# Software-pipelined first layer-norm and projection stage, with the input-row load split and the first adjacency panel's transposes moved into that stage

A Trainium2 kernel in raw Bass, reviewed for correctness before it was run.

## The reference

~~~python
import numpy as np
import jax
import jax.numpy as jnp
def _softmax(x, axis=-1):
    return jax.nn.softmax(x, axis=axis)
def _gelu(x):
    return jax.nn.gelu(x, approximate=True)
def _silu(x):
    return jax.nn.silu(x)
def _sigmoid(x):
    return jax.nn.sigmoid(x)
def _layernorm(x, axis=-1, eps=1e-05):
    m = jnp.mean(x, axis=axis, keepdims=True)
    v = jnp.var(x, axis=axis, keepdims=True)
    return (x - m) / jnp.sqrt(v + eps)
def _scatter_add(tgt, idx, src, axis=0):
    return tgt.at[idx].add(src)
def _segment_sum(src, seg, n):
    return jax.ops.segment_sum(src, seg, n)
kernel_name = 'mk_adj_preln_d4_adj_r2_d4a346'
def setup_inputs(seed: int=0):
    np.random.seed(seed)
    _w = jnp.asarray
    def _rec_inputs():
        import jax
        import jax.numpy as jnp
        _gk = jax.random.key(seed)
        x = -0.000929 + 1 * jax.random.normal(jax.random.fold_in(_gk, 1), (4096, 128), jnp.float32)
        _a = jax.random.bernoulli(jax.random.fold_in(_gk, 2), 0.00390625, (4096, 4096))
        _a = jnp.logical_or(_a, jnp.eye(4096, dtype=bool))
        _af = _a.astype(jnp.float32)
        adj = _af
        return (x, adj)
    x, adj = _rec_inputs()
    def _L0_gnn_setup():
        import jax, jax.numpy as jnp
        import numpy as np
        N = 4096
        F_IN = 128
        F_OUT = 128
        BLOCK = 64
        def _graph_pool(out, adj):
            neg = jnp.asarray(jnp.finfo(out.dtype).min, out.dtype)
            def body(_, adj_blk):
                masked = jnp.where(adj_blk[:, :, None] != 0, out[None, :, :], neg)
                return (None, jnp.max(masked, axis=1))
            _, blocks = jax.lax.scan(body, None, adj.reshape(N // BLOCK, BLOCK, N))
            return blocks.reshape(N, out.shape[-1])
        key = jax.random.key(seed)
        k_in, k_adj, k_w, k_b = jax.random.split(key, 4)
        x = jax.random.normal(k_in, (N, F_IN), dtype=jnp.float32)
        adj = (jax.random.uniform(k_adj, (N, N)) < 0.01).astype(jnp.float32)
        adj = adj.at[jnp.arange(N), jnp.arange(N)].set(1.0)
        stdv = 1.0 / np.sqrt(F_OUT)
        weight = jax.random.uniform(k_w, (F_IN, F_OUT), minval=-stdv, maxval=stdv, dtype=jnp.float32)
        bias = jax.random.uniform(k_b, (F_OUT,), minval=-stdv, maxval=stdv, dtype=jnp.float32)
        return {'input': x, 'adj': adj, 'weight': weight, 'bias': bias}
    _L0_gnn_all = _L0_gnn_setup()
    _L0_gnn_in = {k: v for k, v in _L0_gnn_all.items() if k in ('weight', 'bias')}
    del _L0_gnn_all
    def _L1_gnn_setup():
        import jax, jax.numpy as jnp
        import numpy as np
        N = 8192
        F_IN = 128
        F_OUT = 128
        key = jax.random.key(seed)
        k1, k2, k3 = jax.random.split(key, 3)
        x = jax.random.normal(k1, (N, F_IN), dtype=jnp.float32)
        adj = jax.random.uniform(k2, (N, N), dtype=jnp.float32)
        stdv = 1.0 / np.sqrt(F_OUT)
        w = jax.random.uniform(k3, (2 * F_IN, F_OUT), dtype=jnp.float32, minval=-stdv, maxval=stdv)
        return {'input': x, 'adj': adj, 'weight': w}
    _L1_gnn_all = _L1_gnn_setup()
    _L1_gnn_in = {k: v for k, v in _L1_gnn_all.items() if k in ('weight',)}
    del _L1_gnn_all
    def _L2_gnn_setup():
        import jax, jax.numpy as jnp
        import numpy as np
        EPS = 1e-05
        MIN_NORM = 1e-15
        def _norm(x):
            return jnp.maximum(jnp.linalg.norm(x, axis=-1, keepdims=True), MIN_NORM)
        def _artanh(x):
            return jnp.arctanh(jnp.clip(x, -1.0 + EPS, 1.0 - EPS))
        def expmap0(u):
            un = _norm(u)
            return jnp.tanh(un) * u / un
        def logmap0(y):
            yn = _norm(y)
            return _artanh(yn) * y / yn
        def mobius_matvec(W, x):
            mx = x @ W
            xn = _norm(x)
            mxn = _norm(mx)
            res = jnp.tanh(mxn / xn * _artanh(xn)) * mx / mxn
            zero = jnp.all(mx == 0.0, axis=-1, keepdims=True)
            return jnp.where(zero, 0.0, res)
        def mobius_scalar_mul(r, x):
            xn = _norm(x)
            return jnp.tanh(r * _artanh(xn)) * x / xn
        def _clamp_abs(x, eps=1e-10):
            return jnp.where(x >= 0.0, jnp.maximum(x, eps), jnp.minimum(x, -eps))
        key = jax.random.key(seed)
        k1, k2, k3 = jax.random.split(key, 3)
        N, D_IN, D_OUT = (4096, 128, 128)
        AVG_DEG = 64.0
        v = 0.1 * jax.random.normal(k1, (N, D_IN), dtype=jnp.float32)
        X = expmap0(v)
        mask = (jax.random.uniform(k2, (N, N)) < AVG_DEG / N).astype(jnp.float32)
        mask = mask + jnp.eye(N, dtype=jnp.float32)
        A_hat = mask / mask.sum(-1, keepdims=True)
        W = jax.random.uniform(k3, (D_IN, D_OUT), dtype=jnp.float32)
        return {'X': X, 'A_hat': A_hat, 'W': W}
    _L2_gnn_all = _L2_gnn_setup()
    _L2_gnn_in = {k: v for k, v in _L2_gnn_all.items() if k in ('W',)}
    del _L2_gnn_all
    def _L3_gnn_setup():
        import jax, jax.numpy as jnp
        import numpy as np
        def _lap_mul(A, x):
            d = 1.0 / jnp.sqrt(jnp.sum(A, axis=-1))
            return d[:, None] * (A @ (d[:, None] * x))
        key = jax.random.key(seed)
        k1, k2, k3, k4, k5, k6 = jax.random.split(key, 6)
        N, D_IN, D_OUT = (2048, 128, 128)
        x = jax.random.normal(k1, (N, D_IN), dtype=jnp.float32)
        A = jax.random.uniform(k2, (N, N), dtype=jnp.float32)
        s1 = 1.0 / np.sqrt(D_IN)
        W1 = jax.random.uniform(k3, (D_IN, D_OUT), minval=-s1, maxval=s1, dtype=jnp.float32)
        b1 = jax.random.uniform(k4, (D_OUT,), minval=-s1, maxval=s1, dtype=jnp.float32)
        W2 = jax.random.uniform(k5, (D_IN, D_OUT), minval=-s1, maxval=s1, dtype=jnp.float32)
        b2 = jax.random.uniform(k6, (D_OUT,), minval=-s1, maxval=s1, dtype=jnp.float32)
        return {'x': x, 'A': A, 'W1': W1, 'b1': b1, 'W2': W2, 'b2': b2, 'sigma': 1, 'k': 4}
    _L3_gnn_all = _L3_gnn_setup()
    _L3_gnn_in = {k: v for k, v in _L3_gnn_all.items() if k in ('W1', 'b1', 'W2', 'b2')}
    del _L3_gnn_all
    return {'x': x, 'adj': adj, 'L0_gnn_weight': _L0_gnn_in['weight'], 'L0_gnn_bias': _L0_gnn_in['bias'], 'L1_gnn_weight': _L1_gnn_in['weight'], 'L2_gnn_W': _L2_gnn_in['W'], 'L3_gnn_W1': _L3_gnn_in['W1'], 'L3_gnn_b1': _L3_gnn_in['b1'], 'L3_gnn_W2': _L3_gnn_in['W2'], 'L3_gnn_b2': _L3_gnn_in['b2']}
def reference(x, adj, L0_gnn_weight, L0_gnn_bias, L1_gnn_weight, L2_gnn_W, L3_gnn_W1, L3_gnn_b1, L3_gnn_W2, L3_gnn_b2):
    import jax
    import jax.numpy as jnp
    def _L0_gnn_ref(input, adj, weight, bias):
        import jax, jax.numpy as jnp
        import numpy as np
        N = 4096
        F_IN = 128
        F_OUT = 128
        BLOCK = 64
        def _graph_pool(out, adj):
            neg = jnp.asarray(jnp.finfo(out.dtype).min, out.dtype)
            def body(_, adj_blk):
                masked = jnp.where(adj_blk[:, :, None] != 0, out[None, :, :], neg)
                return (None, jnp.max(masked, axis=1))
            _, blocks = jax.lax.scan(body, None, adj.reshape(N // BLOCK, BLOCK, N))
            return blocks.reshape(N, out.shape[-1])
        h = input @ weight
        out = jnp.maximum(adj @ h + bias, 0.0)
        return _graph_pool(out, adj)
    def _L1_gnn_ref(input, adj, weight):
        import jax, jax.numpy as jnp
        import numpy as np
        N = 8192
        F_IN = 128
        F_OUT = 128
        support = adj @ input
        h = jnp.concatenate([input, support], axis=1)
        return h @ weight
    def _L2_gnn_ref(X, A_hat, W):
        import jax, jax.numpy as jnp
        import numpy as np
        EPS = 1e-05
        MIN_NORM = 1e-15
        def _norm(x):
            return jnp.maximum(jnp.linalg.norm(x, axis=-1, keepdims=True), MIN_NORM)
        def _artanh(x):
            return jnp.arctanh(jnp.clip(x, -1.0 + EPS, 1.0 - EPS))
        def expmap0(u):
            un = _norm(u)
            return jnp.tanh(un) * u / un
        def logmap0(y):
            yn = _norm(y)
            return _artanh(yn) * y / yn
        def mobius_matvec(W, x):
            mx = x @ W
            xn = _norm(x)
            mxn = _norm(mx)
            res = jnp.tanh(mxn / xn * _artanh(xn)) * mx / mxn
            zero = jnp.all(mx == 0.0, axis=-1, keepdims=True)
            return jnp.where(zero, 0.0, res)
        def mobius_scalar_mul(r, x):
            xn = _norm(x)
            return jnp.tanh(r * _artanh(xn)) * x / xn
        def _clamp_abs(x, eps=1e-10):
            return jnp.where(x >= 0.0, jnp.maximum(x, eps), jnp.minimum(x, -eps))
        XW = mobius_matvec(W, X)
        sq = jnp.sum(XW * XW, axis=-1, keepdims=True)
        gamma = 2.0 / jnp.maximum(1.0 - sq, EPS)
        nominator = A_hat @ (gamma * XW)
        denominator = _clamp_abs(A_hat @ (gamma - 1.0))
        two_mean = nominator / denominator
        m = mobius_scalar_mul(0.5, two_mean)
        r = A_hat.sum(-1, keepdims=True)
        AXW = mobius_scalar_mul(r, m)
        return expmap0(jax.nn.relu(logmap0(AXW)))
    def _L3_gnn_ref(x, A, W1, b1, W2, b2, sigma, k):
        import jax, jax.numpy as jnp
        import numpy as np
        def _lap_mul(A, x):
            d = 1.0 / jnp.sqrt(jnp.sum(A, axis=-1))
            return d[:, None] * (A @ (d[:, None] * x))
        z = _lap_mul(A, x) @ W1 + b1
        z = jax.nn.leaky_relu(z, negative_slope=0.1)
        sq = jnp.sum(z * z, axis=-1)
        d2 = sq[:, None] + sq[None, :] - 2.0 * (z @ z.T)
        d2 = jnp.maximum(d2, 0.0)
        S = jnp.sqrt(d2 + 1e-10)
        S = jnp.exp(-S / (2.0 * sigma))
        order = jnp.argsort(-S, axis=-1)
        ranks = jnp.argsort(order, axis=-1)
        S = jnp.where(ranks < k, S, 0.0)
        A2 = S + A
        out = _lap_mul(A2, x) @ W2 + b2
        return out
    h = jnp.maximum(_layernorm(x, axis=-1), 0.0)
    x = x + _L0_gnn_ref(h, adj, L0_gnn_weight, L0_gnn_bias)
    h = jnp.maximum(_layernorm(x, axis=-1), 0.0)
    x = x + _L1_gnn_ref(h, adj, L1_gnn_weight)
    h = jnp.maximum(_layernorm(x, axis=-1), 0.0)
    x = x + _L2_gnn_ref(h, adj, L2_gnn_W)
    h = jnp.maximum(_layernorm(x, axis=-1), 0.0)
    x = x + _L3_gnn_ref(h, adj, L3_gnn_W1, L3_gnn_b1, L3_gnn_W2, L3_gnn_b2, 1, 4)
    return x
_drawn_inputs = setup_inputs
def setup_inputs(seed=0):
    import zlib
    import numpy as np
    out = dict(_drawn_inputs(seed))
    spreads = {}
    factors = {'L0_gnn_bias': 5.577,
     'L2_gnn_W': 8.0,
     'L3_gnn_W1': 8.0,
     'L3_gnn_b1': 8.0,
     'L3_gnn_b2': 8.0}
    for name, (base, spread) in spreads.items():
        noise = np.random.default_rng([zlib.crc32(name.encode()), seed]).standard_normal(out[name].shape)
        drawn = base * np.exp(spread * noise) if base else spread * noise
        out[name] = jnp.asarray(drawn.astype(out[name].dtype))
    for name, factor in factors.items():
        out[name] = (out[name] * factor).astype(out[name].dtype)
    return out
~~~

## The kernel before

This version passed the check below.

Parts that the change does not touch are left out, as marked.

~~~python
import numpy as np
import concourse.bass as bass
from concourse import mybir
from contextlib import ExitStack
F32, BF16, F8, I32, U32 = (mybir.dt.float32, mybir.dt.bfloat16, mybir.dt.float8e4, mybir.dt.int32,
                           mybir.dt.uint32)
F32R = mybir.dt.float32r
ALU = mybir.AluOpType
ACT = mybir.ActivationFunctionType
AX = mybir.AxisListType.X
ts, ds = bass.ts, bass.ds
P = 128
G = 4
LN_EPS = 1e-5
BALL_EPS = 1e-5
MIN_NORM = 1e-15
MIN_DENOMINATOR = 1e-10
DISTANCE_EPS = 1e-10
SLOPE = 0.1
TOP = 4
LIST = 16
MAIN = 5
AHEAD = 6
SLOTS = 16
OVER = LIST - MAIN
FIRSTS = 8
BASE = 9
SELF = 7
BLANKS = 1024
RING = 4
ON_POOL = (1, 4, 7)
ON_ACT = (0, 2, 3, 5, 6)
MORE = (10, 11, 12, 13, 14, 16)
FLT_MAX = float(np.finfo(np.float32).max)
BALL_CLIP = float(np.float32(1.0) - np.float32(BALL_EPS))
ARTANH_CLIP = float(0.5 * np.log((1.0 + BALL_CLIP) / (1.0 - BALL_CLIP)))
def program(nc, x, adj, w0, b0, w1, w2, w31, b31, w32, b32, out):
    N, F = x.shape
    NT = N // P
    NG = NT // G
    FE = F + 1
    FW = 3 * FE
    BPB = 512 // P
    ctx = ExitStack()
    with ctx:
        def sb(name, shape, dt):
            return ctx.enter_context(nc.sbuf_tensor(name, shape, dt))
        def sem(name):
            return ctx.enter_context(nc.semaphore(name))
        adjT_dram = nc.dram_tensor("adjT_panels", (NT, P, NT * P // 2), BF16).ap()
        feat_dram = nc.dram_tensor("pool_features", (N + BLANKS, F), F32).ap()
        over_dram = nc.dram_tensor("overflow_maxima", (N + BLANKS, F), F32).ap()
        g2_dram = nc.dram_tensor("last_features", (N, F), F32).ap()
        X = sb("X", [P, NT, F], F32)
        with ExitStack() as shared:
            spare = shared.enter_context(nc.sbuf_tensor("partsA", [P, NT * FW], BF16))
# ... lines 57 to 61 left out
        with ExitStack() as shared:
            rows = shared.enter_context(nc.sbuf_tensor("rows", [P, 2, N], F32))
# ... lines 64 to 72 left out
        with ExitStack() as shared:
            gath = shared.enter_context(nc.sbuf_tensor("gath", [P, 2, LIST + 8, F], F32))
# ... lines 75 to 96 left out
        W = {k: sb(k, [P, F], F32) for k in ("W0", "W1a", "W1b", "W2", "W31", "W32")}
        B = {k: sb(k, [P, F], F32) for k in ("b0", "b31", "b32")}
# ... lines 99 to 117 left out
        IDX = sb("IDX", [P, NT, LIST], I32)
# ... lines 119 to 127 left out
        DEG = sb("DEG", [P, NT], F32)
        FOUND = sb("FOUND", [P, NT], F32)
# ... lines 130 to 132 left out
        LISTN = sb("LISTN", [P, NT], F32)
# ... lines 134 to 138 left out
        NOROW = sb("NOROW", [P, NT], F32)
        DSTD = sb("DSTD", [P, NT], F32)
        DINV = sb("DINV", [P, NT], F32)
# ... lines 142 to 146 left out
        SQ = sb("SQ", [P, NT], F32)
# ... lines 148 to 152 left out
        SQT = first[:, :, :, :].bitcast(BF16).rearrange("p a b i -> p (a b i)")
        d2, d2c, dist, simil = (sb(k, [P, G, TOP], F32) for k in ("d2", "d2_floored", "dist", "simil"))
        ssum, sdeg, sstd, sinv = (sb(k, [P, G], F32) for k in ("sim_sum", "second_degree", "second_std", "second_inv"))
        at = 4 * P + 4 * G * F
        TI, S = (spare[:, at + k * 2 * NT * TOP:at + (k + 1) * 2 * NT * TOP].bitcast(dt)
                     .rearrange("p (t k) -> p t k", k=TOP) for k, dt in ((0, I32), (1, F32)))
        at += 6 * NT * TOP
        top_v, top_i = (spare[:, at + k * 16 * G:at + (k + 1) * 16 * G].bitcast(dt)
                        .rearrange("p (q k) -> p q k", k=8) for k, dt in ((0, F32), (1, U32)))
        zs = spare[:, 0:4 * P].bitcast(F32).rearrange("p (r c) -> p r c", r=2)
        fin = spare[:, 4 * P:4 * P + 4 * G * F].bitcast(F32).rearrange("p (r q f) -> p r q f", r=2, q=G)
        D2INV = sb("D2INV", [P, NT], F32)
        own_code = D2INV
        sg = sb("sg", [P, G, TOP], F32)
        ring = [ring3[:, k, :, :] for k in range(RING - 1)] + [ring1[:, :, :]]
        piece = panel[:, :, :, :].rearrange("p q b i -> p (q b i)").rearrange("p (c q n) -> p c q n", c=NG, q=G)
        bank = [ctx.enter_context(nc.psum_tensor(f"bank{i}", [P, 512], F32)) for i in range(8)]
        psT, psW = bank[6], bank[7]
        pool_bank = [bank[0], bank[1], bank[4], bank[5]]
        psV = psT
        tri_bank = [bank[2], bank[3]]
        over_ps = psW[:, 2 * P:2 * P + NG * (OVER + 1)]
        first_slot = first[:, :, :, :].rearrange("p a b i -> p (a b i)").rearrange("p (s n) -> p s n", s=SLOTS)
        sq_junk = bank[4][:, :].rearrange("p (q f) -> p q f", q=G)
        s_loaded = sem("inputs_loaded")
        s_first_rows = sem("first_rows_loaded")
        s_w0 = sem("first_weights_loaded")
        s_cleared = sem("floor_and_slots_cleared")
        s_blank = sem("blank_rows_stored")
        s_const = sem("constants_ready")
        s_x = sem("x_group_ready")
        s_stats = sem("stats_ready")
        s_mv = sem("mean_var_ready")
        s_std = sem("std_ready")
        s_rstd = sem("rstd_ready")
        s_norm = sem("norm_ready")
        s_hTp = sem("hT_in_psum")
        s_hT = sem("hT_ready")
        s_hw = sem("hw_in_psum")
# ... lines 192 to 300 left out
        WIDTH = {0: FE, 2: F, 3: FE, 4: F, 5: F}
        ISTEPS_OF_LIST = 11
        LSTEPS = 6
        SPLIT_OF_PREP = {0: 0, 1: 2, 2: 3, 3: 4}
        THIRD = {0: 0, 1: 1, 2: 2, 3: 3, 5: 4}
        FIRST_PAIR = ([(0, c) for c in range(6)] + [(1, c) for c in range(6)]
# ... lines 307 to 330 left out
        def grp(t, g):
            return t[:, ds(g * G, G)]
        def turns(eng, body, first=0):
            body(first, True)
            with eng.Fori(first + 1, NG) as g:
                body(g, False)
        @block.sync
        def _(sp):
            loads = [(W["W1a"], w1[0:F, :]), (W["W1b"], w1[F:2 * F, :]), (W["W2"], w2),
                     (W["W31"], w31), (W["W32"], w32)]
            xr = x.rearrange("(t p) f -> p t f", p=P)
            sp.dma_start(X[:, 0:G, :], xr[:, 0:G, :]).then_inc(s_first_rows, 16)
            sp.dma_start(W["W0"][:, :], w0).then_inc(s_w0, 16)
            sp.dma_start(X[:, G:NT, :], xr[:, G:NT, :]).then_inc(s_loaded, 16)
            for t, a in loads:
                sp.dma_start(t[:, :], a).then_inc(s_loaded, 16)
            for k, a in (("b0", b0), ("b31", b31), ("b32", b32)):
                sp.dma_start(B[k][:, :], a.partition_broadcast(P)).then_inc(s_loaded, 16)
            def load_rows(g, q, peeled):
                t = g * G + q
                for h in range(2):
                    if not (peeled and q < 2):
                        sp.wait_ge(s_tr, 4 * (t - 2) + 2 * (h + 1))
                    sp.dma_start(rows[:, q % 2, h * (N // 2):(h + 1) * (N // 2)],
                                 adj[ts(t, P), h * (N // 2):(h + 1) * (N // 2)]).then_inc(s_rows[q % 2][h], 16)
            def store_panel(g, q):
                t = g * G + q
                sp.wait_ge(s_panel, 4 * (t + 1) + 2)
                sp.dma_start(adjT_dram[ds(t, 1), :, :].rearrange("a p n -> p (a n)"),
                             panel[:, q, :, :].rearrange("p b i -> p (b i)").bitcast(BF16)).then_inc(s_stored[q], 16)
            def turn(g, peeled):
                for q in range(G):
# ... lines 363 to 386 left out
            with sp.If(short > 0):
                with sp.Fori(0, NT) as t:
                    with sp.Fori(0, N // 64) as c:
                        m = t * (N // 64) + c
                        sp.wait_ge(s_gen_used, m + 1)
                        sp.dma_start(general_mask[:, :], adj[ts(t, P), ts(c, 64)]).then_inc(s_gen_m, 16)
                        sp.dma_start(rows[:, :, :].rearrange("p a n -> p (a n)"),
# ... lines 394 to 432 left out
        def _(pe):
            pe.wait_ge(s_const, 8)
            pe.wait_ge(s_w0, 16)
            def aux_transposes(s, g, to=psT):
                pe.wait_ge(s_norm, g + s * NG + 1)
                if s:
                    pe.wait_ge(s_side, 1 + (g if s == 1 else NG if s == 2 else g + NG))
                for q in range(G):
                    i = pe.transpose(to[:, q * P:(q + 1) * P], hn[:, q, :], ident[:, :])
                i.then_inc(s_hTp, 1)
            def aux_products(s, g, to=(psW, psV)):
                pe.wait_ge(s_hT, g + s * NG + 1)
                pe.wait_ge(s_gsc, g + SPLIT_OF_PREP[s] * NG + 1)
                ws = {0: ["W0"], 1: ["W1b", "W1a"], 2: ["W2"], 3: ["W31", "W32"]}[s]
                for w, o in zip(ws, to):
                    for q in range(G):
                        i = pe.matmul(o[:, q * P:(q + 1) * P], hT[:, q * P:(q + 1) * P], W[w][:, :],
                                      start=True, stop=True)
                i.then_inc(s_hw, 1)
            def aux0(g, peeled):
                aux_transposes(0, g)
                aux_products(0, g)
            turns(pe, aux0)
            pe.wait_ge(s_loaded, 16 * 9)
            def transposes(g, q, c):
                if c % 2 == 0:
                    pe.wait_ge(s_rows[q % 2][c // 2], 16 * (g * 2 + q // 2 + 1))
                rb = rows[:, q % 2, :].bitcast(BF16).rearrange("p (n two) -> p n two", two=2)
                pe.wait_ge(s_panel, 4 * (g * G + q) + c + 1)
                o = bank[2 + c % 2][:, :].bitcast(BF16)
                for b in range(8):
                    j = c * 8 + b
                    i = pe.transpose(o[:, b * P:(b + 1) * P], rb[:, j * P:(j + 1) * P, 1], identb[:, :])
                i.then_inc(s_tr, 1)
            def product_chunk(g, q, c, wait_parts):
                t = g * G + q
                if wait_parts:
                    pe.wait_ge(s_parts, c + 1)
                if c == 0:
                    pe.wait_ge(s_agg, t + 1)
                pe.wait_ge(s_panel, 4 * t + c // 2 + 3)
                pe.wait_ge(s_code_used, 8 * t + c + 1)
                pe.sem_inc(waited["pe"], 1)
                for b in range(BPB):
                    j = c * BPB + b
                    i = pe.matmul(bank[q % 2][:, 0:FW], panel[:, q, j, :], parts_of[0][:, j, :],
                                  start=(j == 0), stop=(j == NT - 1))
                if c == NT // BPB - 1:
                    i.then_inc(s_prod, 1)
                for b in range(BPB):
                    i = pe.matmul(bank[4 + c % 4][:, b * P:(b + 1) * P], panel[:, q, c * BPB + b, :],
                                  diag_code[:, :], start=True, stop=True)
                i.then_inc(s_code, 1)
            def turn(g, peeled):
                for q in range(G):
                    before = (g, q - 1) if q else (g - 1, G - 1)
                    for c in range(NT // BPB):
                        if c % 2 == 0:
                            transposes(g, q, c // 2)
                        if not (peeled and q == 0):
                            product_chunk(*before, c, peeled and q == 1)
            turns(pe, turn)
            for c in range(NT // BPB):
                product_chunk(NG - 1, G - 1, c, False)
            pe.wait_ge(s_code_used, 8 * NT + 4)
            def tri_block(g, j):
                if j % BPB == 0:
                    pe.wait_ge(s_piece[j // BPB], 16 * (g + 1))
                pe.wait_ge(s_first, NT * g + j + 1)
                pe.sem_inc(waited["pe"], 1)
                pe.matmul(tri_bank[j % 2][:, :], tri[:, :], piece[:, j // BPB, :, ts(j % BPB, P)],
                          start=True, stop=True).then_inc(s_tri, 1)
            tri_block(0, 0)
# ... lines 506 to 509 left out
            pe.matmul(bank[0][:, 0:NT], tri[:, :], is_over[:, :], start=True, stop=False)
            pe.matmul(bank[0][:, 0:NT], ones_bf[:, :], over_before[:, :], start=False, stop=True).then_inc(s_prefix, 1)
            pe.wait_ge(s_deg, 3)
            pe.wait_ge(s_long, 5)
# ... lines 514 to 644 left out
            def wide_pair(u, s, taken):
                for o, (g, c) in enumerate(FIRST_PAIR):
                    if c == 0:
                        pe.wait_ge(s_sum, taken + g + 1)
                    pe.wait_ge(s_rem, u * NG + (c if c > 5 else 5) + 2)
                    if o == 7:
                        aux_transposes(s, NG - 1)
# ... lines 652 to 678 left out
            def keys(g, first_tile=False):
                for q in range(G):
                    t = g * G + q
                    pe.wait_ge(s_zs, t + 1)
                    for c in range(8):
                        if first_tile and q == 0:
                            if c == 6:
                                z_aux(NG - 1, False)
                            pe.wait_ge(s_zT, c + 1 if c < 6 else NG)
                            pe.wait_ge(s_sqT, c + 1 if c < 6 else NG)
                            if c in (2, 3):
                                pe.wait_ge(s_back_used, NG - 3 + c)
# ... lines 691 to 704 left out
        def _(act):
            act.wait_ge(s_const, 8)
            for s, k in ((s_panel, 2), (s_first, 2), (s_side, 1), (s_keyrow, 8)):
                act.sem_inc(s, k)
            def std_of(s, g):
                n = g + s * NG
                act.wait_ge(s_mv, n + 1)
                act.activation(std[:, :], mv[:, :, 1], ACT.Sqrt, bias=eps_ln[:, 0:1]).then_inc(s_std, 1)
            def hT_of(s, g, of=psT):
                act.wait_ge(s_hTp, g + s * NG + 1)
                act.activation(hT[:, :], of[:, :], ACT.Relu).then_inc(s_hT, 1)
            def side_of(s, g, of=psV):
                act.wait_ge(s_hw, g + s * NG + 1)
                act.copy(grp(side, g), of[:, :].rearrange("p (q f) -> p q f", q=G)).then_inc(s_side, 1)
            def part0(u, g):
                act.wait_ge(s_gsc, g + u * NG + 2)
                act.copy(part(u, g, 0), gsc[:, :, :]).then_inc(s_p0, 1)
            def part1(u, g):
                act.wait_ge(s_rem, g + u * NG + 2)
                act.copy(part(u, g, 1), rem[:, :, :]).then_inc(s_p1, 1)
            def split(u, g):
                part0(u, g)
                part1(u, g)
            def turn(g, peeled, second=False):
                std_of(0, g)
                hT_of(0, g)
                if not (peeled or second):
                    part1(0, g - 2)
                if not peeled:
                    part0(0, g - 1)
            turn(0, True)
            turn(1, False, True)
            with act.Fori(2, NG) as g:
                turn(g, False)
            part1(0, NG - 2)
            split(0, NG - 1)
            def evac_panel(g, q, first_group):
                t = g * G + q
                if not first_group:
                    act.wait_ge(s_stored[q], 16 * g)
                    act.wait_ge(s_code, 8 * (t - G + 1))
                for c in range(4):
                    act.wait_ge(s_tr, 4 * t + c + 1)
                    act.sem_inc(waited["act"], 1)
                    act.activation(panel[:, q, c * 8:(c + 1) * 8, :].rearrange("p b i -> p (b i)"),
                                   bank[2 + c % 2][:, :].bitcast(BF16), ACT.Copy, saturate=False
                                   ).then_inc(s_panel, 1)
            def feat_store(g):
                act.wait_ge(s_post, 2 * (g + 1))
                act.dma_start(feat_dram[ds(g * G * P, G * P), :].rearrange("(t p) f -> p t f", p=P),
                              gsc[:, :, 0:F]).then_inc(s_feat, 16)
            def turn(g, peeled):
                for q in range(G):
                    evac_panel(g, q, peeled)
                    if q == 1 and not peeled:
                        feat_store(g - 1)
                        part0(1, g - 1)
                    if q == 3 and not peeled:
                        part1(1, g - 1)
            turns(act, turn)
            feat_store(NG - 1)
            split(1, NG - 1)
            act.wait_ge(s_deg, 3)
            act.activation(DSTD[:, :], DEG[:, :], ACT.Sqrt).then_inc(s_sstd, 1)
            def first_block(g, j, fresh=False):
                act.wait_ge(s_tri, NT * g + j + 1)
# ... lines 771 to 782 left out
            def clear(g):
                act.wait_ge(s_over_max, g + 1)
                act.activation(over_gath[:, BASE - MAIN:, :].rearrange("p k f -> p (k f)"),
                               ones_col[:, 0:1].to_broadcast([P, (LIST - BASE) * F]), ACT.Copy, scale=0.0
                               ).then_inc(s_over_clear, 1)
            def turn(g, peeled, second=False):
                for j in range(NT):
                    first_block(g, j, peeled)
# ... lines 791 to 813 left out
            def ball_in(g):
# ... lines 815 to 820 left out
                act.wait_ge(s_ssh, g + 1)
                act.activation(nn[:, :, :], ss[:, :, :], ACT.Sqrt).then_inc(s_nn, 1)
                act.wait_ge(s_ratio, g + 1)
                act.activation(v[3][:, :], v[2][:, :], ACT.Ln).then_inc(s_ln, 1)
# ... lines 825 to 832 left out
            def ball_out(g):
                act.wait_ge(s_ssm, NG + g + 1)
                act.activation(nn[:, :, :], ss[:, :, :], ACT.Sqrt).then_inc(s_nn, 1)
                act.wait_ge(s_ratio, NG + g + 1)
                act.activation(v[3][:, :], v[2][:, :], ACT.Ln).then_inc(s_ln, 1)
# ... lines 838 to 842 left out
            def take_wide(g, r, first_pair=False):
                if not first_pair:
                    act.wait_ge(s_back, g - 1)
                act.wait_ge(s_slot, NG * (g + 1) if not first_pair else 2 * NG - 1 + g)
                act.copy(wideT[:, r, :], bank[r][:, :]).then_inc(s_wideT, 1)
            def high(u, g):
                act.wait_ge(s_gsc, g + u * NG + 2)
# ... lines 850 to 882 left out
            def z_out(g):
# ... lines 884 to 886 left out
                act.copy(SQT[0:3, ds(g * G * P, G * P)], psW[0:3, :].bitcast(BF16)[:, 0:G * P]).then_inc(s_sqT, 1)
            def wide_turn(g, r, second=False, last=False):
                if not second:
                    take_wide(g - 1, 1 - r)
# ... lines 891 to 907 left out
            def similarities(g):
                act.wait_ge(s_d2, g + 1)
                act.activation(dist[:, :, :], d2c[:, :, :], ACT.Sqrt, bias=eps_dist[:, 0:1]).then_inc(s_sqrt, 1)
                act.wait_ge(s_sqrt, g + 1)
                act.activation(simil[:, :, :], dist[:, :, :], ACT.Exp, scale=-0.5).then_inc(s_exp, 1)
            def second_std(g):
                act.wait_ge(s_sdeg, g + 1)
                act.activation(sstd[:, :], sdeg[:, :], ACT.Sqrt).then_inc(s_sstd2, 1)
            def last_operand(g):
                act.wait_ge(s_gsc, g + 5 * NG + 2)
# ... lines 918 to 922 left out
            def turn(g, peeled, second_group=False, last=False):
                for q in range(G):
                    t = g * G + q
                    if not (last and q == G - 1):
                        if not (peeled and q == 0):
                            act.wait_ge(s_key, 8 * t)
                        act.copy(zs[:, (q + 1) % 2, :], zT[:, ts(t + 1, P)]).then_inc(s_zs, 1)
                    act.wait_ge(s_keyused, t + 1)
                    for c in range(8):
                        if peeled and q == 0 and c == 6:
                            z_out(NG - 1)
                        act.wait_ge(s_key, 8 * t + c + 1)
                        act.copy(rows[:, q % 2, c * 512:(c + 1) * 512], bank[c][:, :]).then_inc(s_keyrow, 1)
                    if not peeled:
                        if q == 1:
# ... lines 938 to 965 left out
        def _(pool):
# ... lines 967 to 997 left out
            def remainder(u, g):
                pool.wait_ge(s_p0, g + u * NG + 1)
                pool.tensor_tensor(rem[:, :, :], gsc[:, :, :], part(u, g, 0), ALU.subtract).then_inc(s_rem, 1)
            def part2(u, g):
                m = g + THIRD[u] * NG
                pool.wait_ge(s_p1, m + 1)
                pool.tensor_tensor(part(u, g, 2), rem[:, :, :], part(u, g, 1), ALU.subtract).then_inc(s_parts, 1)
                pool.wait_ge(s_parts, m + 1)
            def split(u, g):
# ... lines 1007 to 1029 left out
            def count_lists(g, q):
# ... lines 1031 to 1047 left out
                pool.sem_inc(waited["pool"], 1)
                pool.tensor_tensor(own, own, own_junk[:, :], ALU.subtract).then_inc(s_list, 1)
                pool.wait_ge(s_list, LSTEPS * (t + 1))
                pool.sem_inc(waited["pool"], 1)
# ... lines 1052 to 1059 left out
            def turn(g, peeled):
# ... lines 1061 to 1087 left out
                pool.tensor_tensor(recs[:, :, 1, 0:OVER], blank_now[:, :, MAIN:LIST], recs[:, :, 0, 0:OVER],
                                   ALU.subtract).then_inc(s_list_idx, 1)
                pool.tensor_copy(grp(is_over, g), found[:, :, NT + MAIN]).then_inc(s_list_idx, 1)
                for q in range(1, G):
                    pool.wait_ge(s_list_idx, ISTEPS_OF_LIST * g + 7 + q)
                    pool.tensor_tensor(over_before[:, ds(g * G + q, 1)], over_before[:, ds(g * G + q - 1, 1)],
                                       is_over[:, ds(g * G + q - 1, 1)], ALU.subtract).then_inc(s_list_idx, 1)
                pool.wait_ge(s_list_idx, ISTEPS_OF_LIST * (g + 1))
            turns(pool, turn)
            own_rows(NG - 1)
            split(1, NG - 1)
            pool.wait_ge(s_blank, 32)
            pool.wait_ge(s_feat, 16 * NG)
            pool.wait_ge(s_loaded, 16 * 9)
            pool.wait_ge(s_flag, 1)
            def gathers(g, q):
                t = g * G + q
                pool.wait_ge(s_idx, t + 1)
                pool.wait_ge(s_gath_used, t + 1)
                pool.sem_inc(waited["pool"], 1)
                for k in range(MAIN):
                    pool.indirect_dma_start(main[q][:, k, :], None, feat_dram,
                                            bass.IndirectOffsetOnAxis(idx_now[:, q, k:k + 1], axis=0)
                                            ).then_inc(s_gath[q], 16)
            def gather_overflow(k):
                pool.indirect_dma_start(over_gath[:, k - MAIN, :], None, feat_dram,
# ... lines 1114 to 1148 left out
            def low(u, g):
                pool.wait_ge(s_p0, g + u * NG + 1)
                pool.tensor_tensor(halves[:, ds(g * G, G), 1, :], gsc[:, :, 0:F],
                                   halves[:, ds(g * G, G), 0, :].bitcast(F32), ALU.subtract).then_inc(s_rem, 1)
            def widen(g, c, fresh=False):
                widen_waits(pool, g, c, "pool", fresh)
# ... lines 1155 to 1195 left out
            last_group(1, 1, True)
            with pool.Fori(1, NG // 2 - 1) as h:
                last_group(2 * h, 0)
                last_group(2 * h + 1, 1)
            last_group(NG - 2, 0)
            last_group(NG - 1, 1, last=True)
        @block.vector
        def _(dve):
            V = [t[:, :] for t in v]
            dve.wait_ge(s_const, 8)
            dve.wait_ge(s_first_rows, 16)
            for s, k in ((s_gsc, 1), (s_agg, 2), (s_sum, 4), (s_code_used, 4), (s_fp_used, 4), (s_gath_used, 4), (s_over_clear, 1),
                         (s_keyused, 2), (s_gen_used, 1)):
                dve.sem_inc(s, k)
            def per_row(t2, width=F):
                return t2.unsqueeze(2).to_broadcast([P, G, width])
            def bias3(k):
                return B[k][:, :].unsqueeze(1).to_broadcast([P, G, F])
            def normalise(s, g):
                n = g + s * NG
                dve.wait_ge(s_x, n + 1)
                for q in range(G):
                    i = dve.bn_stats(st[:, q, :], xg[:, q, :])
                i.then_inc(s_stats, 1)
                dve.wait_ge(s_stats, n + 1)
                dve.sem_inc(waited["dve"], 1)
                for q in range(G):
                    i = dve.bn_aggr(mv[:, q, :], st[:, q, :])
                i.then_inc(s_mv, 1)
                dve.wait_ge(s_std, n + 1)
                dve.reciprocal(rstd[:, :], std[:, :]).then_inc(s_rstd, 1)
                dve.wait_ge(s_rstd, n + 1)
                for q in range(G):
                    i = dve.tensor_scalar(hn[:, q, :], xg[:, q, :], mv[:, q, 0:1], rstd[:, q:q + 1],
                                          ALU.subtract, ALU.mult)
                i.then_inc(s_norm, 1)
            def gsc_free(u, g):
                dve.wait_ge(s_rem, g + u * NG + 1)
            def operand(s, g, of=psW):
                u = SPLIT_OF_PREP[s]
                dve.wait_ge(s_hw, g + s * NG + 1)
                gsc_free(u, g)
                ps = of[:, :].rearrange("p (q f) -> p q f", q=G)
                if s == 3:
                    dve.tensor_tensor(gsc[:, :, 0:F], ps, per_row(grp(DINV, g)), ALU.mult).then_inc(s_gsc, 1)
                else:
                    dve.tensor_copy(gsc[:, :, 0:F], ps).then_inc(s_gsc, 1)
            def turn(g, peeled):
                if not peeled:
                    dve.wait_ge(s_loaded, 16 * 9)
                    dve.wait_ge(s_norm, g)
                    dve.wait_ge(s_hTp, g)
                dve.tensor_copy(xg[:, :, :], grp(X, g)).then_inc(s_x, 1)
                normalise(0, g)
                if not peeled:
                    operand(0, g - 1)
            turns(dve, turn)
            operand(0, NG - 1)
            def take_product(u, T, q):
                dve.wait_ge(s_lprod, T + 1)
                w = WIDTH[u]
                dve.tensor_reduce(agg[:, q, 0:w], bank[q][:, 0:3 * w].rearrange("p (k f) -> p f k", k=3),
                                  axis=AX, op=ALU.add).then_inc(s_sum, 1)
            def list_max(g, q, k, first_group=False):
                t = g * G + q
                dve.wait_ge(s_list, LSTEPS * t + 3 + k)
                if k == 0:
                    if q == 0 and not first_group:
                        dve.wait_ge(s_list_idx, ISTEPS_OF_LIST * g)
                    dve.sem_inc(waited["dve"], 1)
                    dve.max(listed[:, q, 0:8], rest[:, :]).then_inc(s_list, 1)
# ... lines 1267 to 1281 left out
            def count_found(g):
# ... lines 1283 to 1287 left out
                dve.tensor_reduce(grp(own_listed, g), found[:, :, NT + LIST:], axis=AX, op=ALU.add
                                  ).then_inc(s_counted, 1)
            def lists(g, q, peeled, second):
                t = g * G + q
                before = (g, q - 1) if q else (0 if second else g - 1, G - 1)
                first_tile = peeled and q == 0
                dve.wait_ge(s_found1, t + 1)
                for ch in range(NT // BPB):
# ... lines 1296 to 1299 left out
                    if q == 0 and not first_tile:
# ... lines 1301 to 1305 left out
                        if ch == 4:
                            dve.wait_ge(s_post, 2 * (before[0] + 1))
                            dve.wait_ge(s_deg_taken, before[0] + 1)
                            dve.sem_inc(s_gsc, 1)
                        if ch == 7:
# ... lines 1311 to 1326 left out
                dve.tensor_tensor(r3, r3, cand[:, :, 1:8], ALU.add).then_inc(s_list, 1)
            def turn(g, peeled, second=False):
                for q in range(G):
                    lists(g, q, peeled, second)
# ... lines 1331 to 1364 left out
            dve.scalar_tensor_tensor(over_pos[:, :], bank[0][:, 0:NT], 2.0, is_over[:, :], ALU.subtract, ALU.mult
                                     ).then_inc(s_over, 1)
            dve.tensor_tensor(missing[:, 0, :], DEG[:, :], FOUND[:, :], ALU.subtract).then_inc(s_deg, 1)
            dve.wait_ge(s_over, 1)
            dve.tensor_scalar(missing[:, 1, :], over_pos[:, :], -P - 0.5, None, ALU.is_lt).then_inc(s_over, 1)
# ... lines 1370 to 1373 left out
            dve.wait_ge(s_sstd, 1)
            dve.reciprocal(DINV[:, :], DSTD[:, :]).then_inc(s_deg, 1)
            dve.wait_ge(s_missing, 1)
            dve.tensor_copy(control[:, :], psT[0:1, 0:1 + 2 * NG]).then_inc(s_flag, 1)
# ... lines 1378 to 1380 left out
            with dve.If(short > 0):
                CH = N // 64
# ... lines 1383 to 1493 left out
            def pool_post(g, step):
# ... lines 1495 to 1499 left out
                if step == 1:
                    dve.wait_ge(s_post, c + 2)
                    dve.tensor_tensor(xg[:, :, :], grp(X, g), agg[:, :, 0:F], ALU.add).then_inc(s_x, 1)
                if step == 5:
                    dve.tensor_tensor(grp(X, g), grp(X, g), agg[:, :, 0:F], ALU.add).then_inc(s_post, 1)
                    dve.wait_ge(s_post, c + 3)
                if step == 2:
                    dve.wait_ge(s_x, n + 1)
                    for q in range(G):
                        i = dve.bn_stats(st[:, q, :], xg[:, q, :])
                    i.then_inc(s_stats, 1)
                if step == 3:
                    dve.wait_ge(s_stats, n + 1)
                    dve.sem_inc(waited["dve"], 1)
                    for q in range(G):
                        i = dve.bn_aggr(mv[:, q, :], st[:, q, :])
                    i.then_inc(s_mv, 1)
                if step == 4:
                    dve.wait_ge(s_std, n + 1)
                    dve.reciprocal(rstd[:, :], std[:, :]).then_inc(s_rstd, 1)
                    dve.wait_ge(s_rstd, n + 1)
                    for q in range(G):
                        i = dve.tensor_scalar(hn[:, q, :], xg[:, q, :], mv[:, q, 0:1], rstd[:, q:q + 1],
                                              ALU.subtract, ALU.mult)
                    i.then_inc(s_norm, 1)
            def remainder(g):
                dve.wait_ge(s_p0, g + 2 * NG + 1)
                dve.tensor_tensor(rem[:, :, :], gsc[:, :, :], part(2, g, 0), ALU.subtract).then_inc(s_rem, 1)
            def part2(g):
                dve.wait_ge(s_p1, g + 2 * NG + 1)
                dve.tensor_tensor(part(2, g, 2), rem[:, :, :], part(2, g, 1), ALU.subtract).then_inc(s_parts, 1)
            def turn(g, peeled, second=False, last=False):
                before = 0 if second else g - 1
                for j in range(NT):
# ... lines 1534 to 1582 left out
            def artanh(c, x_, s_base):
# ... lines 1584 to 1587 left out
                dve.wait_ge(s_hyp, c.up())
                dve.reciprocal(V[8], V[7]).then_inc(s_hyp, 1)
                dve.wait_ge(s_hyp, c.up())
                dve.scalar_tensor_tensor(V[2], t_, 1.0, V[8], ALU.add, ALU.mult).then_inc(s_ratio, 1)
# ... lines 1592 to 1604 left out
                dve.wait_ge(s_hyp, c.up())
                dve.tensor_tensor(V[12], V[9], V[11], ALU.subtract).then_inc(s_hyp, 1)
                dve.wait_ge(s_hyp, c.up())
                dve.tensor_tensor(V[12], V[12], V[10], ALU.mult).then_inc(s_hyp, 1)
# ... lines 1609 to 1611 left out
            ISTEPS = 26
            def operand_ball(g):
# ... lines 1614 to 1618 left out
                artanh(c, nn[:, 0, :], g)
                dve.reciprocal(V[13], nn[:, 0, :]).then_inc(s_hyp, 1)
                dve.wait_ge(s_hyp, c.up())
                dve.reciprocal(V[14], nn[:, 1, :]).then_inc(s_hyp, 1)
                dve.wait_ge(s_hyp, c.up())
                dve.tensor_tensor(V[13], V[13], nn[:, 1, :], ALU.mult).then_inc(s_hyp, 1)
# ... lines 1625 to 1632 left out
                dve.wait_ge(s_hyp, c.up())
                dve.reciprocal(V[8], V[7]).then_inc(s_hyp, 1)
                dve.wait_ge(s_hyp, c.up())
                dve.tensor_scalar(gsc[:, :, F], V[8], 1.0, None, ALU.subtract).then_inc(s_hyp, 1)
                dve.wait_ge(s_hyp, c.up())
                dve.tensor_tensor(V[9], V[8], V[5], ALU.mult).then_inc(s_hyp, 1)
# ... lines 1639 to 1645 left out
            def turn(g, peeled):
# ... lines 1647 to 1654 left out
                dve.wait_ge(s_post, c.up())
                dve.tensor_tensor(xg[:, :, :], grp(X, g), tmp[:, :, :], ALU.add).then_inc(s_x, 1)
                dve.tensor_tensor(grp(X, g), grp(X, g), tmp[:, :, :], ALU.add).then_inc(s_post, 1)
                dve.wait_ge(s_post, c.up())
# ... lines 1659 to 1663 left out
            OSTEPS = 37
# ... lines 1665 to 1856 left out
_INS = ['x', 'adj', 'L0_gnn_weight', 'L0_gnn_bias', 'L1_gnn_weight', 'L2_gnn_W', 'L3_gnn_W1', 'L3_gnn_b1',
        'L3_gnn_W2', 'L3_gnn_b2']
def kernel(**inputs):
# ... lines 1860 to 1863 left out
    for name in _INS:
        a = np.ascontiguousarray(inputs[name])
        arrays[f"in_{name}"] = a
        args.append(nc.dram_tensor(f"in_{name}", a.shape, mybir.dt.from_np(a.dtype), kind="ExternalInput").ap())
    out = nc.dram_tensor("out_x", inputs['x'].shape, F32, kind="ExternalOutput").ap()
# ... lines 1869 to 1871 left out
~~~

## The change

The first normalise, transpose and project stage is unrolled and pipelined. Mean/variance and standard deviation are double-buffered, with `d2` and `v[0]` as the second buffers, so the statistics of group g+1 run ahead of the normalisation of group g. `X` is read in place instead of through `xg`, and its load is split so that early groups need not wait for all rows. The TensorEngine's idle time in groups 2 to 5 transposes the first adjacency tile, and the ScalarEngine evacuates it there.

~~~diff
--- before.py
+++ after.py
@@ -162,8 +162,10 @@
         zs = spare[:, 0:4 * P].bitcast(F32).rearrange("p (r c) -> p r c", r=2)
         fin = spare[:, 4 * P:4 * P + 4 * G * F].bitcast(F32).rearrange("p (r q f) -> p r q f", r=2, q=G)
         D2INV = sb("D2INV", [P, NT], F32)
         own_code = D2INV
+        first_mv = [mv, d2[:, :, 0:nc.vector.BN_AGGR_DIM]]
+        first_std = [std, v[0]]
         sg = sb("sg", [P, G, TOP], F32)
         ring = [ring3[:, k, :, :] for k in range(RING - 1)] + [ring1[:, :, :]]
         piece = panel[:, :, :, :].rearrange("p q b i -> p (q b i)").rearrange("p (c q n) -> p c q n", c=NG, q=G)
         bank = [ctx.enter_context(nc.psum_tensor(f"bank{i}", [P, 512], F32)) for i in range(8)]
@@ -175,8 +177,9 @@
         first_slot = first[:, :, :, :].rearrange("p a b i -> p (a b i)").rearrange("p (s n) -> p s n", s=SLOTS)
         sq_junk = bank[4][:, :].rearrange("p (q f) -> p q f", q=G)
         s_loaded = sem("inputs_loaded")
         s_first_rows = sem("first_rows_loaded")
+        s_more_rows = [sem(f"other_rows_loaded{i}") for i in range(2)]
         s_w0 = sem("first_weights_loaded")
         s_cleared = sem("floor_and_slots_cleared")
         s_blank = sem("blank_rows_stored")
         s_const = sem("constants_ready")
@@ -340,9 +343,10 @@
                      (W["W31"], w31), (W["W32"], w32)]
             xr = x.rearrange("(t p) f -> p t f", p=P)
             sp.dma_start(X[:, 0:G, :], xr[:, 0:G, :]).then_inc(s_first_rows, 16)
             sp.dma_start(W["W0"][:, :], w0).then_inc(s_w0, 16)
-            sp.dma_start(X[:, G:NT, :], xr[:, G:NT, :]).then_inc(s_loaded, 16)
+            sp.dma_start(X[:, G:3 * G, :], xr[:, G:3 * G, :]).then_inc(s_more_rows[0], 16)
+            sp.dma_start(X[:, 3 * G:NT, :], xr[:, 3 * G:NT, :]).then_inc(s_more_rows[1], 16)
             for t, a in loads:
                 sp.dma_start(t[:, :], a).then_inc(s_loaded, 16)
             for k, a in (("b0", b0), ("b31", b31), ("b32", b32)):
                 sp.dma_start(B[k][:, :], a.partition_broadcast(P)).then_inc(s_loaded, 16)
@@ -448,13 +452,8 @@
                     for q in range(G):
                         i = pe.matmul(o[:, q * P:(q + 1) * P], hT[:, q * P:(q + 1) * P], W[w][:, :],
                                       start=True, stop=True)
                 i.then_inc(s_hw, 1)
-            def aux0(g, peeled):
-                aux_transposes(0, g)
-                aux_products(0, g)
-            turns(pe, aux0)
-            pe.wait_ge(s_loaded, 16 * 9)
             def transposes(g, q, c):
                 if c % 2 == 0:
                     pe.wait_ge(s_rows[q % 2][c // 2], 16 * (g * 2 + q // 2 + 1))
                 rb = rows[:, q % 2, :].bitcast(BF16).rearrange("p (n two) -> p n two", two=2)
@@ -463,8 +462,14 @@
                 for b in range(8):
                     j = c * 8 + b
                     i = pe.transpose(o[:, b * P:(b + 1) * P], rb[:, j * P:(j + 1) * P, 1], identb[:, :])
                 i.then_inc(s_tr, 1)
+            for g in range(NG):
+                aux_transposes(0, g)
+                if 2 <= g < 6:
+                    transposes(0, 0, g - 2)
+                aux_products(0, g)
+            pe.wait_ge(s_loaded, 16 * 8)
             def product_chunk(g, q, c, wait_parts):
                 t = g * G + q
                 if wait_parts:
                     pe.wait_ge(s_parts, c + 1)
@@ -483,15 +488,14 @@
                     i = pe.matmul(bank[4 + c % 4][:, b * P:(b + 1) * P], panel[:, q, c * BPB + b, :],
                                   diag_code[:, :], start=True, stop=True)
                 i.then_inc(s_code, 1)
             def turn(g, peeled):
-                for q in range(G):
+                for q in range(1 if peeled else 0, G):
                     before = (g, q - 1) if q else (g - 1, G - 1)
                     for c in range(NT // BPB):
                         if c % 2 == 0:
                             transposes(g, q, c // 2)
-                        if not (peeled and q == 0):
-                            product_chunk(*before, c, peeled and q == 1)
+                        product_chunk(*before, c, peeled and q == 1)
             turns(pe, turn)
             for c in range(NT // BPB):
                 product_chunk(NG - 1, G - 1, c, False)
             pe.wait_ge(s_code_used, 8 * NT + 4)
@@ -724,39 +728,48 @@
                 act.copy(part(u, g, 1), rem[:, :, :]).then_inc(s_p1, 1)
             def split(u, g):
                 part0(u, g)
                 part1(u, g)
-            def turn(g, peeled, second=False):
-                std_of(0, g)
+            def first_std_of(g):
+                act.wait_ge(s_mv, g + 1)
+                if g > 1:
+                    act.wait_ge(s_rstd, g - 1)
+                act.activation(first_std[g % 2][:, :], first_mv[g % 2][:, :, 1], ACT.Sqrt, bias=eps_ln[:, 0:1]
+                               ).then_inc(s_std, 1)
+            def evac_chunk(t, q, c):
+                act.wait_ge(s_tr, 4 * t + c + 1)
+                act.sem_inc(waited["act"], 1)
+                act.activation(panel[:, q, c * 8:(c + 1) * 8, :].rearrange("p b i -> p (b i)"),
+                               bank[2 + c % 2][:, :].bitcast(BF16), ACT.Copy, saturate=False
+                               ).then_inc(s_panel, 1)
+            first_std_of(0)
+            for g in range(NG):
+                if g + 1 < NG:
+                    first_std_of(g + 1)
                 hT_of(0, g)
-                if not (peeled or second):
+                if g > 1:
                     part1(0, g - 2)
-                if not peeled:
+                if g > 0:
                     part0(0, g - 1)
-            turn(0, True)
-            turn(1, False, True)
-            with act.Fori(2, NG) as g:
-                turn(g, False)
+                if 2 <= g < 6:
+                    evac_chunk(0, 0, g - 2)
             part1(0, NG - 2)
             split(0, NG - 1)
             def evac_panel(g, q, first_group):
                 t = g * G + q
                 if not first_group:
                     act.wait_ge(s_stored[q], 16 * g)
                     act.wait_ge(s_code, 8 * (t - G + 1))
                 for c in range(4):
-                    act.wait_ge(s_tr, 4 * t + c + 1)
-                    act.sem_inc(waited["act"], 1)
-                    act.activation(panel[:, q, c * 8:(c + 1) * 8, :].rearrange("p b i -> p (b i)"),
-                                   bank[2 + c % 2][:, :].bitcast(BF16), ACT.Copy, saturate=False
-                                   ).then_inc(s_panel, 1)
+                    evac_chunk(t, q, c)
             def feat_store(g):
                 act.wait_ge(s_post, 2 * (g + 1))
                 act.dma_start(feat_dram[ds(g * G * P, G * P), :].rearrange("(t p) f -> p t f", p=P),
                               gsc[:, :, 0:F]).then_inc(s_feat, 16)
             def turn(g, peeled):
                 for q in range(G):
-                    evac_panel(g, q, peeled)
+                    if not (peeled and q == 0):
+                        evac_panel(g, q, peeled)
                     if q == 1 and not peeled:
                         feat_store(g - 1)
                         part0(1, g - 1)
                     if q == 3 and not peeled:
@@ -1097,9 +1110,9 @@
             own_rows(NG - 1)
             split(1, NG - 1)
             pool.wait_ge(s_blank, 32)
             pool.wait_ge(s_feat, 16 * NG)
-            pool.wait_ge(s_loaded, 16 * 9)
+            pool.wait_ge(s_loaded, 16 * 8)
             pool.wait_ge(s_flag, 1)
             def gathers(g, q):
                 t = g * G + q
                 pool.wait_ge(s_idx, t + 1)
@@ -1204,9 +1217,9 @@
             V = [t[:, :] for t in v]
             dve.wait_ge(s_const, 8)
             dve.wait_ge(s_first_rows, 16)
             for s, k in ((s_gsc, 1), (s_agg, 2), (s_sum, 4), (s_code_used, 4), (s_fp_used, 4), (s_gath_used, 4), (s_over_clear, 1),
-                         (s_keyused, 2), (s_gen_used, 1)):
+                         (s_keyused, 2), (s_gen_used, 1), (s_x, NG)):
                 dve.sem_inc(s, k)
             def per_row(t2, width=F):
                 return t2.unsqueeze(2).to_broadcast([P, G, width])
             def bias3(k):
@@ -1239,19 +1252,47 @@
                 if s == 3:
                     dve.tensor_tensor(gsc[:, :, 0:F], ps, per_row(grp(DINV, g)), ALU.mult).then_inc(s_gsc, 1)
                 else:
                     dve.tensor_copy(gsc[:, :, 0:F], ps).then_inc(s_gsc, 1)
-            def turn(g, peeled):
-                if not peeled:
-                    dve.wait_ge(s_loaded, 16 * 9)
+            def first_stats(g):
+                if g > 0:
+                    dve.wait_ge(s_mv, g)
+                if g == 1:
+                    dve.wait_ge(s_more_rows[0], 16)
+                if g == 3:
+                    dve.wait_ge(s_more_rows[1], 16)
+                for q in range(G):
+                    i = dve.bn_stats(st[:, q, :], X[:, g * G + q, :])
+                i.then_inc(s_stats, 1)
+                dve.wait_ge(s_stats, g + 1)
+                if g > 1:
+                    dve.wait_ge(s_norm, g - 1)
+                dve.sem_inc(waited["dve"], 1)
+                for q in range(G):
+                    i = dve.bn_aggr(first_mv[g % 2][:, q, :], st[:, q, :])
+                i.then_inc(s_mv, 1)
+            def first_norm(g):
+                dve.wait_ge(s_std, g + 1)
+                if g > 0:
                     dve.wait_ge(s_norm, g)
+                dve.reciprocal(rstd[:, :], first_std[g % 2][:, :]).then_inc(s_rstd, 1)
+                dve.wait_ge(s_rstd, g + 1)
+                if g > 0:
                     dve.wait_ge(s_hTp, g)
-                dve.tensor_copy(xg[:, :, :], grp(X, g)).then_inc(s_x, 1)
-                normalise(0, g)
-                if not peeled:
+                dve.sem_inc(waited["dve"], 1)
+                for q in range(G):
+                    i = dve.tensor_scalar(hn[:, q, :], X[:, g * G + q, :], first_mv[g % 2][:, q, 0:1], rstd[:, q:q + 1],
+                                          ALU.subtract, ALU.mult)
+                i.then_inc(s_norm, 1)
+            first_stats(0)
+            for g in range(NG):
+                if g + 1 < NG:
+                    first_stats(g + 1)
+                first_norm(g)
+                if g > 0:
                     operand(0, g - 1)
-            turns(dve, turn)
             operand(0, NG - 1)
+            dve.wait_ge(s_loaded, 16 * 8)
             def take_product(u, T, q):
                 dve.wait_ge(s_lprod, T + 1)
                 w = WIDTH[u]
                 dve.tensor_reduce(agg[:, q, 0:w], bank[q][:, 0:3 * w].rearrange("p (k f) -> p f k", k=3),
~~~

## The check

The check is the build for the chip, then a run in the instruction-level simulator with its race detector on. The run must end, and the outputs must be finite and agree with the reference within bounds. The ways it can end:

A. it passes
B. a data race: two accesses to the same memory (SBUF, PSUM or DRAM) that nothing orders, a PSUM bank conflict among them
C. a semaphore race: a wait that different increments can meet, or an increment or clear that is not ordered with a wait and can change what the wait sees
D. deadlock or hang: instructions wait on each other for ever, whether the build finds the cycle, the simulator stops, or the run times out
E. NaN or inf turns up in an output or on the way
F. wrong values: finite, but they differ from the reference by more than the check allows
G. a read of memory that was never written or still holds another tile's data, or an access out of bounds
H. the build refuses the kernel: no space, an operand or instruction that the hardware rules do not allow, or a check of the builder such as low-precision accumulation
I. the chip stops the program with an error

## The review, before the run

Sizes: NT = 32, G = 4, NG = 8.

**Statistics buffers.**
- `st` has one copy. `bn_stats` of group g follows `dve.wait_ge(s_mv, g)`, so `bn_aggr` of g-1 has finished reading it.
- `first_mv[g % 2]` is rewritten after `dve.wait_ge(s_norm, g - 1)`, which is the normalisation of g-2. The Sqrt read of g-2 came before that, because `first_norm(g-2)` waited on `s_std`.
- `first_std[g % 2]` is rewritten after `act.wait_ge(s_rstd, g - 1)`, the reciprocal of g-2.
- `rstd` is guarded by `s_norm >= g`, and `hn` by `s_hTp >= g`.
- `first_norm` reads `bn_aggr` output on the same engine. ScalarE waited on `s_mv` before raising `s_std`, so that read is ordered.

**Borrowed tiles.** `d2` is `[P, G, 4]`, so its slice matches `mv`. `v[0]` is used as `[P, G]` elsewhere. Their visible uses come in much later layers, after VectorE has waited `s_std >= 8`. The allocation of `v` is not shown. If it shared bytes with `rows`, there would be a race.

**Input rows.** `X[:, G:3 * G]` covers groups 1 and 2, awaited at g == 1. `X[:, 3 * G:NT]` covers groups 3 to 7, awaited at g == 3. Group 0 has `s_first_rows`.

**`s_loaded`.** Five weights and three biases make 8 DMAs, or 128. All three visible waits became `16 * 8`. A leftover 144 in unseen code would hang.

**`s_x`.** Eight increments disappear and `(s_x, NG)` adds 8 up front. The next waits, at n + 1 with n = g + 8, keep their meaning. `s_stats`, `s_mv`, `s_std`, `s_rstd` and `s_norm` still end the stage at 8.

**Early transposes.** TensorE runs chunks c = 0..3 at g = 2..5.
- `s_panel` starts at 2. The waits for 1, 2, 3 and 4 therefore mean free, free, evac 0 done, evac 1 done. Banks 2 and 3 are not rewritten while being read.
- ScalarE waits `s_tr >= c + 1` before each evacuation.
- Tile 0 leaves `s_panel` at 6. Tile 1 asks for 5, 6, 7, 8, and `store_panel(0, 0)` asks for 6.
- Both peeled turns skip q = 0 exactly once. Products start at q = 1 for tile 0, with the `s_parts` waits kept.

**PSUM banks.** The stage uses banks 6 and 7 for projection and 2 and 3 for the panel. `aux_transposes(0, g)` rewrites bank 6 only after `aux_products(0, g-1)` waited on `s_hT`. Bank 7 is guarded by `s_gsc`. The skill's PSUM page makes a shared bank and quadrant dangerous for two engines; no such overlap was found.

**Deadlock, trip g.**
- VectorE: stats g+1, norm g, operand g-1.
- ScalarE: std g+1, hT g, part1 g-2, part0 g-1, evac g-2.
- TensorE: transpose g, panel chunk g-2, products g.
- Std g+1 needs only stats g+1, which precede norm g, and reciprocal g-1.
- Products g need `s_gsc >= g + 1`, from operand g-1, which needs products g-1 and remainder g-2. Remainder g-2 follows part0 of g-2 on ScalarE's trip g-1.
- The panel chunk needs the row DMA and an evacuation two trips back. Visible `load_rows` has no wait for the first two tiles.

No cycle appears.

**Panel written earlier.** The old evacuation followed the whole first stage; now it starts at g = 2. Stage-0 scratch such as `hn`, `gsc` and `rem` is also live in later panel phases, so aliasing with `panel` is unlikely. Pool work before its first remainder is still ordered, because `part1(0, 0)` waits on `s_rem` first.

**Numerics.** The operations and operands are the same; `xg` was only a copy of `X`. The later first write of `xg` happens before its reads.

**Build.** Two more semaphores and valid slices. `transposes` and `evac_chunk` are defined before use.

Least trust: the unseen allocations behind `v` and `panel`, and any unseen `s_loaded` wait.

A 0.86, B 0.05, C 0.01, D 0.04, E 0.005, F 0.01, G 0.01, H 0.01, I 0.005

Forecast: A

## The result

The version failed with a data race.

~~~text
PsumBankConflict: PSUM bank conflict (core 0): PE WRITE(bank7) and the earlier DVE READ(bank7) both use PSUM bank 7, partitions 0-31, and nothing orders them: the earlier instruction is DVE instruction #112 and engine PE is only synchronized with DVE instructions through #111. Two engines may not access one 2048-byte PSUM bank within the same 32-partition quadrant at the same time, reads included and whether or not their bytes overlap (here partitions 0-127 on DVE and 0-127 on PE): the bank is one single-ported RAM per partition and the hardware does not arbitrate. On trn2 the NEFF runs to completion and NRT reports TRAINIUM_NC_ERROR_TYPE_PSUM_COLLISION (NRT_EXEC_COMPLETED_WITH_ERR, code 1004), a colliding read can return corrupted data and a colliding Activation or DVE write is mostly dropped; measured for every pairing of a PE write, an Activation read or write and a DVE read or write in one block, clean across quadrants and across banks. Order the two with a semaphore wait, or put them on different banks. (neuron-cc's scheduler fences such pairs, in a pass concourse does not run; Tile serializes the accesses to each PSUM bank.)
Prior Instruction I-8301 : DVE TensorCopy wait:S[remainder_ready]>=8 out=[dt.float32@gsc_set:[[516, 128], [129, 4], [1, 128]]] in=[dt.float32@bank7_set:[[512, 128], [1, 512]]]  update:S[operand_ready]++1
Current Instruction I-883 :  PE Matmult out=[dt.float32@bank7_set:[[512, 128], [1, 128]]] in=[dt.bfloat16@diag_code_set:[[128, 128], [1, 128]], dt.float8e4@panel_set+1536:[[16384, 128], [1, 128]]] start_tensor_calc=True stop_tensor_calc=True tile_size=(128, 128) tile_position=(0, 0) 
~~~

## The repair

A later version passed the same check. Against the failing version:

~~~diff
--- before.py
+++ after.py
@@ -467,18 +467,20 @@
                 aux_transposes(0, g)
                 if 2 <= g < 6:
                     transposes(0, 0, g - 2)
                 aux_products(0, g)
             pe.wait_ge(s_loaded, 16 * 8)
             def product_chunk(g, q, c, wait_parts):
                 t = g * G + q
                 if wait_parts:
                     pe.wait_ge(s_parts, c + 1)
+                    if c == 3:
+                        pe.wait_ge(s_gsc, NG + 1)
                 if c == 0:
                     pe.wait_ge(s_agg, t + 1)
                 pe.wait_ge(s_panel, 4 * t + c // 2 + 3)
                 pe.wait_ge(s_code_used, 8 * t + c + 1)
                 pe.sem_inc(waited["pe"], 1)
                 for b in range(BPB):
                     j = c * BPB + b
                     i = pe.matmul(bank[q % 2][:, 0:FW], panel[:, q, j, :], parts_of[0][:, j, :],
                                   start=(j == 0), stop=(j == NT - 1))
~~~

## Why

**The two accesses.** Bank 7 is `psW`, from `psT, psW = bank[6], bank[7]`. The last step of the first stage on VectorE, `operand(0, NG - 1)`, copies bank 7 into `gsc`. It runs `dve.tensor_copy(gsc[:, :, 0:F], ps).then_inc(s_gsc, 1)`. With u = 0 and g = 7, `gsc_free` waits for `s_rem` at 8, which matches `wait:S[remainder_ready]>=8` in the message.

The write is the second matmul loop of `product_chunk`, into `bank[4 + c % 4]`. The panel offset 1536 is 12 × 128, so j = 12. With BPB = 4, that is c = 3, b = 0 in panel slot q = 0. Chunk 3 writes `bank[7]`. This is tile 0, whose products run in the peeled turn at q = 1.

**The count.** VectorE's compute instructions in the stage are 8 × (4 `bn_stats` + 4 `bn_aggr`), 8 × (1 `reciprocal` + 4 `tensor_scalar`) and 8 copies: 64 + 40 + 8 = 112. Leaving waits and `sem_inc` uncounted, #112 is the copy of `operand(0, 7)` and #111 is that of `operand(0, 6)`. TensorE's last `s_gsc` wait is in `aux_products(0, 7)`, at `g + SPLIT_OF_PREP[s] * NG + 1` = 8. `s_gsc` starts at 1, so 8 covers operands 0 to 6. That is exactly "through #111".

**What TensorE waits for before chunk 3.**
- `s_parts` at c + 1 = 4, which concerns groups 0 to 3.
- `s_panel` at 4·0 + 1 + 3 = 4.
- `s_code_used` at 4, met by the preload of 4.
- Before it in TensorE's order, `transposes(0, 1, 0)` and `transposes(0, 1, 1)` ask `s_panel` for 5 and 6.

ScalarE's preload of 2 plus tile 0's four evacuations make 6. All these `s_panel` waits are therefore met by work done in ScalarE's trips 2 to 5. None of them implies `operand(0, 7)`.

**What ordered it before.** In the old version, tile 0's evacuations followed `split(0, NG - 1)` on ScalarE. Its `part0(0, 7)` waits for `s_gsc` at 9, the increment of `operand(0, 7)`. TensorE's `transposes(0, 0, 2)` asked `s_panel` for 3, so it could not pass until the first evacuation was done. Bank 7 was thus released by way of ScalarE, through `s_panel`. Moving the evacuations into the first stage removed that edge.

Only chunk 3 is exposed. Chunk 2 writes bank 6, whose last stage reader is `hT_of(0, 7)`, and TensorE waited on `s_hT` for it. At chunk 4, `transposes(0, 1, 2)` asks `s_panel` for 7. That needs tile 1's first evacuation, which still follows `split(0, NG - 1)`.

**The repair.** `if c == 3: pe.wait_ge(s_gsc, NG + 1)` sits under `if wait_parts:`, which holds only for tile 0. NG + 1 = 9 is reached only by the increment attached to `operand(0, 7)`'s copy, so the read has ended before the matmul starts. This cures the fault rather than hiding it. No cycle arises: the copy needs `s_hw` from `aux_products(0, 7)`, earlier in TensorE's order, and a remainder that does not depend on chunk 3. The version with this wait passed.

The split row load, the new `s_loaded` counts, the `s_x` preload, and the `first_mv` and `first_std` buffers have nothing to do with the message.

**Not settled.** The failing run stopped at this conflict, so it does not show what values it would have produced. No run of a repair that keeps the early evacuations but orders the bank elsewhere is shown.

## On a chip

Yes, where the two overlap: by the Trainium skill's page "PSUM — Partial Sum Buffer", a TensorE write and a VectorE read in one bank and quadrant are not arbitrated, the run ends with status 1004, and the read mostly returns wrong data. By the code, a matmul that lands before the copy would also put code products where group 7's projected features should be. Whether the timing on a chip brings the two together was not run.

## The review in hindsight

The review missed the fault and gave B only 0.05. The step that failed was the conclusion "no such overlap was found", drawn from "The stage uses banks 6 and 7 for projection and 2 and 3 for the panel" and "Bank 7 is guarded by `s_gsc`". Both hold inside the stage, but the review did not ask whether that guard also covered the next user.

That guard, `pe.wait_ge(s_gsc, g + SPLIT_OF_PREP[s] * NG + 1)`, releases, for g above 0, the previous group's read in this stage. For g = 7 it stops at 8, and the last read raises `s_gsc` to 9. The next writer of bank 7 is printed in `product_chunk` as `bank[4 + c % 4]`, so c = 3 hits it.

The review even had the decisive numbers: "Tile 0 leaves `s_panel` at 6. Tile 1 asks for 5, 6, 7, 8". The first two asks are already met when the stage ends, so they no longer imply anything about `split(0, NG - 1)`. Asking what the old `s_panel` wait had carried, namely `part0(0, 7)` waiting for `s_gsc` at 9, would have exposed the loss.

The paragraph "Panel written earlier" weighed whether `panel` shared bytes with stage scratch and whether Pool's early work stayed ordered, but not which orders TensorE had drawn from the late evacuation. The bounds on the statistics buffers, the rows, `s_loaded` and `s_x` were not contradicted by the run.

## What to carry to other kernels

When work is moved earlier, list every wait that its semaphore increments used to satisfy, and ask what else each of those waits ordered through program order on the moved engine. For each PSUM bank shared by two stages, check each engine's last access in the first stage against the other engines' first accesses in the next, because a guard that releases the previous trip does not by itself cover the final trip. A wait for a count that the moved work already reaches says nothing about what that engine does after the moved work.
